# A change to a kernel

A Trainium2 kernel in raw Bass. Each change is traced through the code before it is run; then its result is given, and at the end why.

## The inputs

The reference program's inputs, by name, type and shape:

~~~text
x: float32 [64, 32, 256]
ctx_768: float32 [64, 257, 192]
L0_xattn_Wq: float32 [256, 256]
L0_xattn_bq: float32 [256]
L0_xattn_Wk: float32 [192, 256]
L0_xattn_bk: float32 [256]
L0_xattn_Wv: float32 [192, 256]
L0_xattn_bv: float32 [256]
L0_xattn_Wo: float32 [256, 256]
L0_xattn_bo: float32 [256]
L0_attn_Wq: float32 [256, 256]
L0_attn_bq: float32 [256]
L0_attn_Wk: float32 [256, 256]
L0_attn_bk: float32 [256]
L0_attn_Wv: float32 [256, 256]
L0_attn_bv: float32 [256]
L0_attn_Wo: float32 [256, 256]
L0_attn_bo: float32 [256]
L0_ffn_w_shared_in: float32 [256, 512]
L0_ffn_w_shared_out: float32 [256, 256]
L0_ffn_w1_shared: float32 [256, 512]
L0_ffn_w2: float32 [8, 256, 256]
L0_ffn_w_gate: float32 [256, 8]
L0_ffn_gate_bias: float32 [8]
~~~

## The kernel

This version passes the check below. Parts that the changes do not touch are left out, as marked.

~~~python
import concourse.bass as bass
from concourse import mybir
from contextlib import ExitStack
f32 = mybir.dt.float32
f32r = mybir.dt.float32r
ALU = mybir.AluOpType
ACT = mybir.ActivationFunctionType
AX = mybir.AxisListType
B, T, D = 64, 32, 256
S, C = 257, 192
H, HD = 16, 16
P = 128
TOK = B * T
NT = TOK // P
G = P // T
NG = B // G
HG = P // T
NHG = H // HG
DC = D // P
# ... lines 20 to 27 left out
def perceiver_kernel(nc, x, ctx, xwq, xbq, xwk, xbk, xwv, xbv, xwo, xbo, awq, abq, awk, abk, awv, abv,
                     awo, abo, w_in, w_out, w1, w2, w_gate, gate_bias, out):
    stack = ExitStack()
    with stack:
        def sb(name, shape, dt=f32, on=stack):
            return on.enter_context(nc.sbuf_tensor(name, shape, dt))
        def sem(name, on=stack):
            return on.enter_context(nc.semaphore(name))
        pb = stack.enter_context(nc.psum_tensor("pb", [P, 8, 512], f32))
# ... lines 37 to 42 stand in the diff
        W2l = sb("W2l", [P, NG, D], f32r)
        mean_var = sb("mean_var", [P, NT, 2])
        bnst = sb("bnst", [P, NT, 6])
        var_eps = sb("var_eps", [P, NT])
# ... lines 47 to 50 left out
        gate_b = sb("gate_b", [P, E])
        aw_raw = QT[:, 0, :].rearrange("p (k c n) -> p k c n", k=4, c=DC)
        wi_raw = QT[:, 1, :].rearrange("p (c k n) -> p c k n", c=DC, k=2)
# ... lines 54 to 59 stand in the diff
        cross = ExitStack()
        with cross:
            def sc(name, shape, dt=f32):
                return sb(name, shape, dt, cross)
            KVh = sc("KVh", [P, 2, 2, D], f32r)
            KVl = sc("KVl", [P, 2, 2, D], f32r)
            QTh = sc("QTh", [P, DC, TOK], f32r)
            QTl = sc("QTl", [P, DC, TOK], f32r)
            KL = sc("KL", [P, B, DC, 2], f32r)
# ... lines 69 to 75 stand in the diff
            ctx_in = [sem(f"ctx_in{k}", cross) for k in range(2)]
            ctx_v = ctx[:, 0:KT * P, :].rearrange("b (p t) c -> b p t c", t=KT)
            LOADS = 64
            def load_context(sp, n, k):
                for x in range(2):
                    src = ctx_v[n * 2 + x] if isinstance(n, int) else ctx_v[bass.ds(n * 2 + x, 1)].rearrange("a p t c -> p (a t) c")
                    sp.dma_start(CXl[k][:, x], src[:, :, 0:P]).then_inc(ctx_in[k], 16)
                    sp.dma_start(CXh[k][:, :, x], src[:, :, P:C]).then_inc(ctx_in[k], 16)
            pro = ExitStack()
            with pro:
# ... lines 86 to 95 left out
                shift = sp0("shift", [P, NT])
# ... lines 97 to 113 left out
                with nc.Block() as block:
# ... lines 115 to 128 left out
                    def _(pool):
# ... lines 130 to 141 left out
                        nc.gpsimd.affine_select(out=hrt[:], in_=ones[:, 0:64].rearrange("p (h d) -> p h d", d=16),
                                                compare_op=ALU.is_ge, fill=0.0, base=0,
                                                pattern=[[-T, 4], [0, 16]], channel_multiplier=1).then_inc(const_step, 1)
                        pool.wait_ge(const_step, 2)
                        nc.gpsimd.affine_select(out=head_mask[:], in_=hmt[:], compare_op=ALU.is_ge, fill=0.0,
                                                base=HD - 1, pattern=[[HD, 8]], channel_multiplier=-1)
                        for par in range(2):
                            o = head_rows[:, par, 64 * par:64 * par + 64].rearrange("p (h d) -> p h d", d=16)
                            last = nc.gpsimd.affine_select(out=o, in_=hrt[:], compare_op=ALU.is_ge, fill=0.0,
                                                           base=T - 1, pattern=[[T, 4], [0, 16]], channel_multiplier=-1)
                        last.then_inc(consts, 1)
                        for b in range(4):
                            t = slice(4 * b, 4 * b + 4)
                            pool.wait_ge(aggr, b + 1)
                            nc.gpsimd.tensor_scalar(var_eps[:, t], mean_var[:, t, 1], EPS, None, ALU.add).then_inc(eps_added, 1)
# ... lines 157 to 159 left out
                            nc.gpsimd.tensor_tensor(shift[:, t], mean_var[:, t, 0], rstd[:, t], ALU.mult).then_inc(shift_step, 1)
                            pool.wait_ge(shift_step, 2 * b + 1)
                            nc.gpsimd.tensor_scalar(shift[:, t], shift[:, t], -1.0, None, ALU.mult).then_inc(shift_step, 1)
# ... lines 163 to 208 left out
                    def _(dve):
# ... lines 210 to 230 left out
                        def split_q(b):
                            for co in range(DC):
                                dve.wait_ge(q_hi, 2 * b + co + 1)
                                nc.vector.scalar_tensor_tensor(QTl[:, co, 512 * b:512 * b + 512], pb[:, 4 + co, :], bq4[:, co:co + 1],
                                                               QTh[:, co, 512 * b:512 * b + 512].bitcast(f32),
                                                               ALU.add, ALU.subtract).then_inc(q_lo, 1)
# ... lines 237 to 270 left out
                        nc.vector.tensor_reduce(pair_mask[:], head_mask[:].rearrange("p (j e) -> p e j", e=2), AX.X, ALU.add)
                        nc.vector.tensor_reduce(stacked_id[:], ident[:].rearrange("p (b q) -> p q b", q=T), AX.X, ALU.add)
                        split_q(3)
                    @block.tensor
                    def _(pe):
# ... lines 276 to 285 left out
                        def project(b):
                            pe.wait_ge(xt_lo, 2 * b + 2)
                            for co in range(DC):
                                if b:
                                    pe.wait_ge(q_lo, 2 * b + co - 1)
                                cs = slice(co * P, co * P + P)
                                bs = slice(512 * b, 512 * b + 512)
# ... lines 293 to 311 left out
                        def last_token(v, bank, off):
                            for c in range(DC):
                                cs = slice(c * P, c * P + P)
# ... lines 315 to 326 left out
            TR = [sc(f"TR{k}", [P, 2, 3 * KT * P], f32r) for k in range(2)]
            KR = [sc(f"KR{k}", [P, DC, 2, 2, SP_], f32r) for k in range(2)]
            VR = [sc(f"VR{k}", [P, 2, KT, D]) for k in range(2)]
            QB = [sc(f"QB{k}", [P, 2, DC, HG, T], f32r) for k in range(2)]
            SC = [sc(f"SC{k}", [P, NHG, S]) for k in range(2)]
            PR = [sc(f"PR{k}", [P, NHG, S]) for k in range(2)]
            PTs = [sc(f"PTs{k}", [P, KT, NHG * P]) for k in range(2)]
            PL = sc("PL", [P, NHG, G])
            neg_max = [sc(f"neg_max{k}", [P, NHG]) for k in range(2)]
            sums = [sc(f"sums{k}", [P, NHG, 2]) for k in range(2)]
            recip = sc("recip", [P, NHG, G])
            RST, PST = sc("RST", [P, NHG * G, T]), sc("PST", [P, NHG * G, T])
            parts = [sc(f"part{k}", [P, DC * G, T]) for k in range(2)]
            w2raw = sc("w2raw", [P, D])
            names = ("t_done", "t_hi", "t_lo", "k_done", "k_hi", "k_lo", "q_ready", "key_ready", "v_done", "v_evac",
                     "s_done", "clipped", "neg_max_ready", "exp_done", "pl_copied", "pt_done", "pt_act",
                     "pt_dve", "pv_done", "recip_done", "rst_ready", "pst_ready", "rt_done", "fin_step", "o_free",
                     "w2_in", "w2_hi", "w2_lo", "pads", "k_crossed", "v_crossed", "pt_crossed")
            (t_done, t_hi, t_lo, k_done, k_hi, k_lo, q_ready, key_ready, v_done, v_evac, s_done, clipped,
             neg_max_ready, exp_done, pl_copied, pt_done, pt_act, pt_dve, pv_done, recip_done, rst_ready, pst_ready,
             rt_done, fin_step, o_free, w2_in, w2_hi, w2_lo, pads, k_crossed, v_crossed, pt_crossed) = (sem(n, cross) for n in names)
            psK, psP, psS, psO, psM = (pb[:, 0, :], pb[:, 1, :]), (pb[:, 2, :], pb[:, 3, :]), (pb[:, 4, :], pb[:, 5, :]), pb[:, 6, :], pb[:, 7, :]
# ... lines 349 to 355 stand in the diff
            def over_pairs(eng, step):
                for j in range(2):
                    step(0, j, j)
# ... lines 359 to 367 left out
            with nc.Block() as block:
                @block.sync
                def _(sp):
# ... lines 371 to 381 left out
                    sp.dma_start(gate_b[:], gate_bias.rearrange("(a n) -> a n", a=1).broadcast_to([P, E])).then_inc(raw_in, 16)
                    def step(i, j, p):
# ... lines 384 to 386 left out
                        if j == 0:
                            reach(sp, w2_lo, i)
                            src = w2_v[i] if isinstance(i, int) else w2_v[bass.ds(i, 1)].rearrange("a p n -> p (a n)")
                            sp.dma_start(w2raw[:], src).then_inc(w2_in, 16)
                    over_pairs(sp, step)
                @block.gpsimd
                def _(pool):
# ... lines 394 to 396 left out
                    def queries(b, k):
                        reach(pool, s_done, (b - 1) * 2)
                        for part, q in enumerate((QTh, QTl)):
                            src = q[:, :, bass.ds(b * T, T)].bitcast(f32).unsqueeze(2).broadcast_to([P, DC, HG, T])
                            msk = half_mask[:].unsqueeze(1).unsqueeze(3).broadcast_to([P, DC, HG, T])
                            last = nc.gpsimd.tensor_tensor(QB[k][:, part], src, msk, ALU.mult)
                        last.then_inc(q_ready, 1)
                    def last_keys(p, k):
                        reach(pool, s_done, (p - 1) * 4)
                        src = KL[:, bass.ds(p * 2, 2), :, :].bitcast(f32).rearrange("p x c h -> p c h x")
                        for c in range(DC):
                            last = nc.gpsimd.tensor_copy(KR[k][:, c, :, :, LAST:S].rearrange("p h x o -> p h (x o)"), src[:, c])
                        last.then_inc(key_ready, 1)
                    def last_probabilities(b, k, col):
                        pool.wait_ge(exp_done, (b + 1) * 4)
                        apart(pool)
                        nc.gpsimd.tensor_copy(PL[:, :, col], PR[k][:, :, LAST]).then_inc(pl_copied, 1)
                    def spread(i):
                        reach(pool, rt_done, i)
                        pool.wait_ge(recip_done, i * 2 + 2)
                        apart(pool)
                        sid = stacked_id[:].unsqueeze(1).broadcast_to([P, NHG * G, T])
                        nc.gpsimd.tensor_tensor(RST[:], sid, recip[:].rearrange("p g b -> p (g b)").unsqueeze(2).broadcast_to([P, NHG * G, T]),
                                                ALU.mult).then_inc(rst_ready, 1)
                        pool.wait_ge(pl_copied, i * 4 + 4)
                        nc.gpsimd.tensor_tensor(PST[:], sid, PL[:].rearrange("p g b -> p (g b)").unsqueeze(2).broadcast_to([P, NHG * G, T]),
# ... lines 423 to 425 left out
                    def step(i, j, p):
# ... lines 427 to 438 left out
                        if j == 1:
                            pool.wait_ge(w2_in, i * 16 + 16)
                            apart(pool)
                            nc.gpsimd.tensor_copy(W2h[:, bass.ds(i, 1), :], w2raw[:].unsqueeze(1)).then_inc(w2_hi, 1)
                            pool.wait_ge(w2_hi, i + 1)
                            apart(pool)
                            nc.gpsimd.tensor_tensor(W2l[:, bass.ds(i, 1), :], w2raw[:].unsqueeze(1),
                                                    W2h[:, bass.ds(i, 1), :].bitcast(f32), ALU.subtract).then_inc(w2_lo, 1)
# ... lines 447 to 450 left out
                def _(act):
# ... lines 452 to 466 left out
                    def exponentials(b, k, n, par, gs):
                        for g in gs:
# ... lines 469 to 475 left out
                            nc.scalar.activation(PR[k][:, g, :], SC[k][:, g, :], ACT.Exp, bias=neg_max[k][:, g:g + 1],
                                                 accum_out=sums[par][:, g, k:k + 1]).then_inc(exp_done, 1)
# ... lines 478 to 506 left out
                def _(dve):
# ... lines 508 to 510 left out
                    def keys_lo(n, k, c):
                        dve.wait_ge(k_hi, n * 2 + c + 1)
                        nc.vector.scalar_tensor_tensor(KR[k][:, c, 1, :, 0:LAST], psK[c].rearrange("p (x n) -> p x n", x=2), bk[:, c:c + 1],
                                                       KR[k][:, c, 0, :, 0:LAST].bitcast(f32), ALU.add, ALU.subtract).then_inc(k_lo, 1)
                    def clip(b, k, c):
                        dve.wait_ge(s_done, b * 2 + c + 1)
# ... lines 517 to 530 left out
                    def finish_first(i):
# ... lines 532 to 534 left out
                        nc.vector.tensor_tensor(parts[0][:].rearrange("p (c b) q -> p c b q", c=DC),
                                                psM[:, 0:DC * P].rearrange("p (c b q) -> p c b q", c=DC, b=G), vl, ALU.mult).then_inc(fin_step, 1)
                        dve.wait_ge(fin_step, i * 3 + 1)
                        nc.vector.scalar_tensor_tensor(parts[1][:], o[:, :, 0, :], pair_mask[:, 0:1], parts[0][:],
                                                       ALU.mult, ALU.add).then_inc(fin_step, 1)
                    def finish_second(i):
                        o = psO.rearrange("p (cb e q) -> p cb e q", e=2, q=T)
                        dve.wait_ge(fin_step, i * 3 + 2)
                        nc.vector.scalar_tensor_tensor(parts[0][:], o[:, :, 1, :], pair_mask[:, 1:2], parts[1][:],
                                                       ALU.mult, ALU.add).then_inc(fin_step, 1)
# ... lines 545 to 583 left out
                def _(pe):
# ... lines 585 to 597 left out
                    def keys(n, k, phase):
# ... lines 599 to 607 left out
                        for m, (w, t) in enumerate(PASSES):
                            for h in ((0, 1), (1, 0))[phase]:
                                c = h ^ phase
                                last = nc.tensor.matmul(psK[c][:, h * KT * P:h * KT * P + KT * P], KV[w][ROWS[h], 0, 1, c * P:c * P + P],
                                                        TR[k][ROWS[h], t, HIGH:HIGH + KT * P], start=False, stop=(phase, m) == (1, 2),
                                                        skip_group_check=True)
# ... lines 614 to 639 left out
                    def scores(b, x, n, k, c):
# ... lines 641 to 649 left out
                        last.then_inc(s_done, 1)
# ... lines 651 to 673 left out
                    def finish(i):
# ... lines 675 to 677 left out
                        for m, rst in enumerate((PST, RST)):
                            o = psM[:, m * DC * P:(m + 1) * DC * P].rearrange("p (c n) -> p c n", c=DC)
                            for par in range(2):
                                rhs = rst[:].rearrange("p (c e b) q -> p e c (b q)", c=DC, e=2)[:, par]
                                last = nc.tensor.matmul(o, head_rows[:, par, :], rhs, start=par == 0, stop=par == 1)
# ... lines 683 to 743 left out
        decay = sb("decay", [P, T])
        KTm = sb("KTm", [P, DC, TOK])
        V = OT[:].rearrange("p t c n -> p t (c n)")
        def split_mm(o, pairs, start=True, stop=True):
            n = len(pairs)
            for a, (lhs, rhs) in enumerate(pairs):
# ... lines 750 to 761 stand in the diff
        probT = sb("probT", [P, H, T])
        nmax, psum_, prec = (sb(n, [P, H]) for n in ("nmax", "psum_", "prec"))
        names = ("staged", "kb_ready", "s_done", "logit_ready", "nmax_ready", "shift_ready", "exp_done", "psum_ready",
                 "prec_ready", "prob_ready", "probT_ready", "pv_done", "even_ready", "both_ready", "o_hi", "o_lo",
                 "j_done", "x2_ready", "st_ready", "mv_ready", "ve_ready", "rs_ready", "xn_ready", "kt_done", "g_hi",
                 "g_lo", "lg_done", "l_done", "lg_read", "gneg_ready", "gexp_done", "th_done", "half_ready",
                 "hid_ready", "grec_ready", "gprob_ready", "top_ready", "idx_ready", "idf_ready", "hot0_ready", "hot_ready",
# ... lines 769 to 775 stand in the diff
        def scores(pe, t, k):
            wait(pe, "kb_ready", t * 2 + 2)
            wait(pe, "staged", t + 1)
# ... lines 779 to 787 stand in the diff
            wait(act, "pv_done", t - 1)
            nc.scalar.activation(QS[k][:], QT[:, :, bass.ds(t * P, P)], ACT.Copy)
            for b in range(G):
                r = slice(T * b, T * b + T)
                last = nc.scalar.activation(VM[k][r, b:b + 1, :], V[r, bass.ds(t, 1), :], ACT.Copy)
# ... lines 793 to 800 stand in the diff
        def shift(dve, t):
            wait(dve, "nmax_ready", t + 1)
            wait(dve, "exp_done", t)
            nc.vector.tensor_tensor(shifted[:], logit[:], nmax[:].unsqueeze(2).broadcast_to([P, H, T]),
                                    ALU.add).then_inc(F["shift_ready"], 1)
        def exponentials(act, t):
            wait(act, "shift_ready", t + 1)
            wait(act, "prob_ready", t)
            nc.scalar.activation(expo[:], shifted[:], ACT.Exp).then_inc(F["exp_done"], 1)
        def totals(dve, t):
            wait(dve, "exp_done", t + 1)
            nc.vector.tensor_reduce(psum_[:], expo[:], AX.X, ALU.add).then_inc(F["psum_ready"], 1)
            wait(dve, "psum_ready", t + 1)
            nc.vector.reciprocal(prec[:], psum_[:]).then_inc(F["prec_ready"], 1)
        def probabilities(pool, t):
            wait(pool, "prec_ready", t + 1)
            wait(pool, "probT_ready", t)
            nc.gpsimd.tensor_tensor(prob[:], expo[:], prec[:].unsqueeze(2).broadcast_to([P, H, T]),
# ... lines 819 to 823 left out
        NB = 4
        BW = TOK // NB
        blk = ExitStack()
        with blk:
# ... lines 828 to 835 left out
            (o_hi, o_lo, y_done, x1_ready, st_ready, mv_ready, ve_ready, rs_ready, xn_done, tr_done, tr_hi, tr_lo,
             p_done, p_evac, bq4_ready, cols_step) = (sem("a_" + n, blk) for n in (
                 "o_hi", "o_lo", "y_done", "x1_ready", "st_ready", "mv_ready", "ve_ready", "rs_ready", "xn_done",
# ... lines 839 to 841 left out
            ii = sb("ii", [P, G, T], mybir.dt.int32, blk)
            dist = [sb(f"dist{k}", [P, G, T], f32, blk) for k in range(4)]
# ... lines 844 to 847 left out
            with nc.Block() as block:
# ... lines 849 to 852 left out
                def over_blocks(eng, step):
                    step(0, True, False)
                    with eng.Fori(1, NB - 1) as k:
                        step(k, False, False)
                    step(NB - 1, False, True)
                @block.scalar
                def _(act):
                    def split_o(k):
                        act.wait_ge(y_done, k * 4)
                        for c in range(DC):
                            nc.scalar.activation(oh[:, c, :].rearrange("p (t n) -> p t n", n=P), OT[:, bass.ds(k * 4, 4), c, :], ACT.Identity,
                                                 bias=bcol[:, 0, c:c + 1]).then_inc(o_hi, 1)
                    def evacuate(k, outputs=range(6)):
                        act.wait_ge(bq4_ready, 1)
                        act.wait_ge(wi_lo, 2)
                        for m in outputs:
                            act.wait_ge(p_done, k * 6 + m + 1)
                            src = pb[:, 6 + m % 2, :]
                            if m < 2:
                                last = nc.scalar.activation(QT[:, m, bass.ds(k * BW, BW)], src, ACT.Identity,
                                                            bias=bq4[:, m:m + 1], scale=SCALE)
                            elif m < 4:
                                last = nc.scalar.activation(KTm[:, m - 2, bass.ds(k * BW, BW)], src, ACT.Identity,
# ... lines 876 to 914 left out
                def _(dve):
                    dve.wait_ge(raw_in, 16 * RAW_LOADS)
                    nc.vector.tensor_scalar(bq4[:], bcol[:, 1, :], SCALE, None, ALU.mult).then_inc(bq4_ready, 1)
                    def split_o(k):
                        for c in range(DC):
                            dve.wait_ge(o_hi, k * 2 + c + 1)
                            nc.vector.scalar_tensor_tensor(ol[:, c, :].rearrange("p (t n) -> p t n", n=P), OT[:, bass.ds(k * 4, 4), c, :],
                                                           bcol[:, 0, c:c + 1], oh[:, c, :].bitcast(f32).rearrange("p (t n) -> p t n", n=P),
                                                           ALU.add, ALU.subtract).then_inc(o_lo, 1)
# ... lines 924 to 936 left out
                    def step(k, first, last):
                        for t in range(4):
                            dve.wait_ge(y_done, k * 4 + t + 1)
                            nc.vector.tensor_tensor(X[:, bass.ds(k * 4 + t, 1), :], pb[:, t, 0:D].unsqueeze(1),
                                                    X[:, bass.ds(k * 4 + t, 1), :], ALU.add).then_inc(x1_ready, 1)
# ... lines 942 to 972 left out
                    def statistics(k, t):
                        dve.wait_ge(x1_ready, k * 4 + t + 1)
                        apart(dve)
                        nc.vector.bn_stats(st[:, t, :], X[:, bass.ds(k * 4 + t, 1), :].rearrange("p a n -> p (a n)")).then_inc(st_ready, 1)
# ... lines 977 to 983 left out
                def _(pool):
                    def step(k, first, last):
                        if last:
                            for c in range(DC):
                                pool.wait_ge(p_evac, 3 + c)
                                block_keys(0, 0, c).then_inc(F["kb_ready"], 1)
# ... lines 990 to 992 left out
                        apart(pool)
                        nc.gpsimd.tensor_scalar(ve[:], mv[:, :, 1], EPS, None, ALU.add).then_inc(ve_ready, 1)
# ... lines 995 to 999 left out
                    nc.gpsimd.iota(ii[:], pattern=[[T, G], [1, T]], base=0, channel_multiplier=-1).then_inc(dist_step, 1)
# ... lines 1001 to 1003 left out
                    nc.gpsimd.affine_select(out=dist[1][:], in_=dist[0][:], compare_op=ALU.is_ge, fill=MASKED, base=0,
                                            pattern=[[-T, G], [-1, T]], channel_multiplier=1).then_inc(dist_step, 1)
                    pool.wait_ge(dist_step, 3)
                    nc.gpsimd.affine_select(out=dist[2][:], in_=dist[1][:], compare_op=ALU.is_ge, fill=0.0, base=0,
                                            pattern=[[-T, G], [0, T]], channel_multiplier=1).then_inc(dist_step, 1)
                    pool.wait_ge(dist_step, 4)
                    nc.gpsimd.affine_select(out=dist[3][:], in_=dist[2][:], compare_op=ALU.is_ge, fill=0.0, base=T - 1,
                                            pattern=[[T, G], [0, T]], channel_multiplier=-1).then_inc(dist_step, 1)
# ... lines 1012 to 1018 left out
                    for c in range(DC):
                        block_keys(1, 1, c).then_inc(F["kb_ready"], 1)
                @block.tensor
                def _(pe):
# ... lines 1023 to 1029 left out
                    def project(k):
                        pe.wait_ge(aw_lo, 4)
                        pe.wait_ge(tr_lo, k * 2 + 2)
                        for m in range(6):
# ... lines 1034 to 1040 left out
                            else:
                                for h in range(2):
                                    ts = slice(P * (2 * (m - 4) + h), P * (2 * (m - 4) + h) + P)
# ... lines 1044 to 1046 left out
                    def step(k, first, last):
# ... lines 1048 to 1051 left out
                        for t in range(4):
                            if not first:
                                pe.wait_ge(x1_ready, k * 4 + t - 3)
                            ts = slice(P * t, P * t + P)
# ... lines 1056 to 1060 left out
                        for c in range(DC):
                            if first:
                                pe.wait_ge(aw_lo, c + 1)
                            else:
                                pe.wait_ge(tr_lo, k * 2 + c - 1)
                            for t in range(4):
                                pe.wait_ge(xn_done, k * 4 + t + 1)
                                mm = nc.tensor.transpose(pb[:, 4 + c, P * t:P * t + P], xnb[:, t, c * P:c * P + P], ident[:])
                            mm.then_inc(tr_done, 1)
                    over_blocks(pe, step)
                    pe.wait_ge(x1_ready, (NB - 1) * 4 + 1)
                    scores(pe, 0, 0)
                    project(NB - 1)
        fin = ExitStack()
        with fin:
            def sf(name, shape, dt=f32):
                return sb(name, shape, dt, fin)
            even2, both2 = sf("even2", [P, DC * G, T]), sf("both2", [P, DC * G, T])
# ... lines 1079 to 1092 left out
            def pipeline(eng, step):
                for s in (-1, 0, 1):
                    step(s, s % 2)
                with eng.Fori(1, (NT - 2) // 2) as m:
                    for par in range(2):
                        step(m * 2 + par, par)
                for s in range(NT - 2, NT + 1):
                    step(s, s % 2)
            def attends(s):
                return not isinstance(s, int) or s + 1 < NT
            def starts(s):
                return isinstance(s, int) and s == -1
            def prepares(s):
                return not isinstance(s, int) or s + 2 < NT
# ... lines 1107 to 1110 left out
            with nc.Block() as block:
                @block.sync
                def _(sp):
                    out_v = out.rearrange("b t d -> (b t) d").rearrange("(n p) d -> n p d", p=P)
                    with sp.Fori(0, NT) as t:
                        sp.wait_ge(F["tile_done"], t + 1)
                        sp.dma_start(out_v[bass.ds(t, 1)].rearrange("a p n -> p a n"), X[:, bass.ds(t, 1), :]).then_inc(F["stored"], 16)
                    sp.wait_ge(F["stored"], 16 * NT)
                @block.gpsimd
                def _(pool):
                    def add_unit2(t):
                        wait(pool, "weighted_ready", t * 2 + 1)
                        wait(pool, "tile_done", t)
                        nc.gpsimd.tensor_tensor(pair2[:], weighted[:, 0, 0], weighted[:, 0, 1], ALU.add).then_inc(F["pair_sum"], 1)
                    def add_unit4(t):
                        wait(pool, "weighted_ready", t * 2 + 2)
                        nc.gpsimd.tensor_tensor(pair4[:], weighted[:, 1, 0], weighted[:, 1, 1], ALU.add).then_inc(F["pair_sum"], 1)
                        wait(pool, "pair_sum", t * 2 + 2)
                        nc.gpsimd.tensor_tensor(pair4[:], pair2[:], pair4[:], ALU.add).then_inc(F["pairs_ready"], 1)
                        wait(pool, "pairs_ready", t + 1)
                        wait(pool, "acc_chain", t * ACC + ACC)
                        apart(pool)
                        xt = X[:, bass.ds(t, 1), :]
# ... lines 1134 to 1148 stand in the diff
                            wait(pool, "mv_ready", u + 1)
                            wait(pool, "xn_ready", u)
                            apart(pool)
                            nc.gpsimd.tensor_scalar(ve2[:], mv2[:, 1:2], EPS, None, ALU.add).then_inc(F["ve_ready"], 1)
# ... lines 1153 to 1157 left out
                def _(act):
                    def weigh(t, par, k):
# ... lines 1160 to 1164 left out
                        for h in range(2):
                            e = 2 * (m - 1) + h
                            last = nc.scalar.activation(weighted[:, k, h], pb[:, 6 + (m + par) % 2, D * h:D * h + D], ACT.Copy,
                                                        scale=gw[par][:, e:e + 1])
                        last.then_inc(F["weighted_ready"], 1)
                    def step(s, par):
                        u = s + 1
                        if hides(s):
                            wait(act, "kt_done", s + 1)
                            wait(act, "l_done", s * 2)
                            nc.scalar.activation(gh[:], psG[:, 0:D].rearrange("p (c t) -> p c t", c=DC), ACT.Copy).then_inc(F["g_hi"], 1)
                        if attends(s) and not starts(s):
# ... lines 1177 to 1184 left out
                        if prepares(s):
                            stage(act, s + 2, par)
                        if attends(s):
                            wait(act, "both_ready", u + 1)
                            wait(act, "j_done", u)
                            for c in range(DC):
                                last = nc.scalar.activation(o2h[:, c, :].rearrange("p (b q) -> p b q", b=G), both2[:, G * c:G * c + G, :],
                                                            ACT.Identity, bias=bcol[:, 3, c:c + 1])
                            last.then_inc(F["o_hi"], 1)
                        if hides(s):
# ... lines 1195 to 1197 left out
                            nc.scalar.activation(HTh[par][:], psG.rearrange("p (a c t) -> p a c t", a=2, c=DC), ACT.Copy).then_inc(F["ht_hi"], 1)
                        if expands(s):
                            weigh(s - 1, 1 - par, 0)
                        if expands(s):
                            weigh(s - 1, 1 - par, 1)
                    pipeline(act, step)
                @block.vector
                def _(dve):
                    def accumulate(t, par, m, halves=(0, 1)):
                        xt = X[:, bass.ds(t, 1), :]
                        wait(dve, "ex_done", t * 5 + m + 1)
                        bank = 6 + (m + par) % 2
                        if m == 0:
                            wait(dve, "x2_ready", t + 1)
                            nc.vector.tensor_tensor(xt, pb[:, bank, 0:D].unsqueeze(1), xt, ALU.add).then_inc(F["acc_chain"], 1)
                            return
                        wait(dve, "gw_ready", t + 1)
                        for h in halves:
                            e = 2 * (m - 1) + h
                            wait(dve, "acc_chain", t * ACC + m + h)
                            nc.vector.scalar_tensor_tensor(xt, pb[:, bank, D * h:D * h + D].unsqueeze(1), gw[par][:, e:e + 1], xt,
                                                           ALU.mult, ALU.add).then_inc(F["acc_chain"], 1)
                    def silu_half(s, a):
                        wait(dve, "th_done", s * 2 + a + 1)
                        nc.vector.scalar_tensor_tensor(half[:, a, :], th[:, a, :], 1.0, pb[:, 4 + a, 0:HID], ALU.add, ALU.mult).then_inc(F["half_ready"], 1)
# ... lines 1223 to 1228 left out
                    def step(s, par):
                        u, po = s + 1, 1 - par
                        if hides(s):
# ... lines 1232 to 1239 stand in the diff
                            totals(dve, u)
                        if expands(s):
                            accumulate(s - 1, po, 1)
                        if hides(s):
                            wait(dve, "lg_done", s + 1)
                            wait(dve, "gexp_done", s)
                            nc.vector.tensor_tensor(lg[:], psG[:, 0:E], gate_b[:], ALU.add).then_inc(F["lg_read"], 1)
                            wait(dve, "lg_read", s + 1)
                            nc.vector.tensor_reduce(gneg[:], lg[:], AX.X, ALU.max, negate=True).then_inc(F["gneg_ready"], 1)
                        if attends(s) and not starts(s):
                            turn(dve, u)
                        if hides(s):
# ... lines 1252 to 1259 left out
                            apart(dve)
                            nc.vector.max(top8[:], gprob[:]).then_inc(F["top_ready"], 1)
                            hidden(s, 1)
                        if attends(s):
                            wait(dve, "pv_done", u + 1)
                            o = psO2.rearrange("p (cb e q) -> p cb e q", e=2, q=T)
                            nc.vector.tensor_scalar(even2[:], o[:, :, 0, :], pair_mask[:, 0:1], None, ALU.mult).then_inc(F["even_ready"], 1)
                        if hides(s):
                            wait(dve, "top_ready", s + 1)
                            apart(dve)
                            nc.vector.max_index(idx[:], top8[:], gprob[:]).then_inc(F["idx_ready"], 1)
                        if attends(s):
                            wait(dve, "even_ready", u + 1)
                            wait(dve, "o_hi", u)
                            nc.vector.scalar_tensor_tensor(both2[:], o[:, :, 1, :], pair_mask[:, 1:2], even2[:], ALU.mult, ALU.add).then_inc(F["both_ready"], 1)
# ... lines 1275 to 1279 left out
                        if attends(s):
                            wait(dve, "o_hi", u + 1)
                            for c in range(DC):
                                last = nc.vector.scalar_tensor_tensor(o2l[:, c, :].rearrange("p (b q) -> p b q", b=G), both2[:, G * c:G * c + G, :],
                                                                      bcol[:, 3, c:c + 1], o2h[:, c, :].bitcast(f32).rearrange("p (b q) -> p b q", b=G),
                                                                      ALU.add, ALU.subtract)
                            last.then_inc(F["o_lo"], 1)
                        if hides(s):
                            wait(dve, "hot0_ready", s + 1)
                            nc.vector.scalar_tensor_tensor(hot[:], cols[:], idf[:, 1:2], hot0[:], ALU.is_equal, ALU.add).then_inc(F["hot_ready"], 1)
                            wait(dve, "ht_hi", s + 1)
                            nc.vector.tensor_tensor(HTl[par][:].rearrange("p a c t -> p (a c t)"), psG, HTh[par][:].bitcast(f32).rearrange("p a c t -> p (a c t)"),
# ... lines 1292 to 1295 left out
                            nc.vector.tensor_tensor(gw[par][:], hot[:], gprob[:], ALU.mult).then_inc(F["gw_ready"], 1)
                        if expands(s):
                            accumulate(s - 1, po, 3, (0,))
                        if attends(s):
                            wait(dve, "j_done", u + 1)
                            xu = X[:, bass.ds(u, 1), :]
                            nc.vector.tensor_tensor(xu, psJ[:, 0:D].unsqueeze(1), xu, ALU.add).then_inc(F["x2_ready"], 1)
                            wait(dve, "x2_ready", u + 1)
                            apart(dve)
                            nc.vector.bn_stats(st2[:], xu.rearrange("p a n -> p (a n)")).then_inc(F["st_ready"], 1)
                            wait(dve, "st_ready", u + 1)
                            apart(dve)
                            nc.vector.bn_aggr(mv2[:], st2[:]).then_inc(F["mv_ready"], 1)
                        if prepares(s):
                            masked(dve, s + 2)
                        if expands(s):
                            accumulate(s - 1, po, 3, (1,))
                        if attends(s):
                            wait(dve, "rs_ready", u + 1)
                            wait(dve, "kt_done", u)
# ... lines 1316 to 1321 stand in the diff
                    def experts(t, par, units):
                        wait(pe, "ht_lo", t + 1)
                        for m in units:
                            name, freed = (("acc_chain", t * ACC), ("weighted_ready", t * 2), ("acc_chain", t * ACC + 1),
                                           ("acc_chain", t * ACC + 3), ("weighted_ready", t * 2 + 1))[m]
                            wait(pe, name, freed)
                            bank = 6 + (m + par) % 2
                            if m == 0:
                                last = split_mm(pb[:, bank, 0:D], [((HTh[par][:, 0, c], HTl[par][:, 0, c]), (WSh[:, c], WSl[:, c])) for c in range(DC)])
                            else:
                                last = split_mm(pb[:, bank, :].rearrange("p (e n) -> p e n", e=2),
                                                [((HTh[par][:, 1, c], HTl[par][:, 1, c]),
                                                  (W2h[:, 4 * (m - 1) + c:4 * m:2, :], W2l[:, 4 * (m - 1) + c:4 * m:2, :])) for c in range(DC)])
                            last.then_inc(F["ex_done"], 1)
                    def step(s, par):
                        u, po = s + 1, 1 - par
                        if hides(s):
                            wait(pe, "xn_ready", s + 1)
                            wait(pe, "ht_lo", s)
                            for c in range(DC):
                                last = nc.tensor.transpose(psG[:, P * c:P * c + P], xn2[:, P * c:P * c + P], ident[:])
# ... lines 1343 to 1345 left out
                        if hides(s):
                            wait(pe, "g_lo", s + 1)
                            split_mm(psG[:, 0:E], [((gh[:, c], gl[:, c]), (WGh[:, c], WGl[:, c])) for c in range(DC)]).then_inc(F["lg_done"], 1)
# ... lines 1349 to 1351 left out
                        if attends(s):
                            wait(pe, "probT_ready", u + 1)
                            wait(pe, "both_ready", u)
                            for b in range(G):
# ... lines 1356 to 1362 stand in the diff
                            last.then_inc(F["pv_done"], 1)
                        if expands(s):
                            experts(s - 1, po, (2,))
                        if hides(s):
                            wait(pe, "hid_ready", s * 2 + 2)
                            wait(pe, "lg_read", s + 1)
                            for a in range(2):
                                for c in range(DC):
                                    o = (a * DC + c) * P
                                    last = nc.tensor.transpose(psG[:, o:o + P], hid[:, a, P * c:P * c + P], ident[:])
# ... lines 1373 to 1375 left out
                        if attends(s):
                            wait(pe, "o_lo", u + 1)
                            wait(pe, "x2_ready", u)
                            split_mm(psJ[:, 0:D], [((o2h[:, c], o2l[:, c]), (AWh[:, 3, c, :], AWl[:, 3, c, :])) for c in range(DC)], stop=False)
                            nc.tensor.matmul(psJ[:, 0:D], ones_row[:], bias_rows[:, 1, :], start=False, stop=True).then_inc(F["j_done"], 1)
                        if prepares(s):
                            scores(pe, s + 2, par)
# ... lines 1383 to 1408 left out
~~~

## The check

Each version is built for the chip and then run in the instruction-level simulator with its race detector on. The run must end, and the outputs must be finite and agree with the reference within bounds. A version can fail by a data race, a semaphore race, a deadlock, NaN or inf, wrong values, a read of memory that it has not written, or a refusal by the build. The simulator fills memory that was never written with NaN and refuses most reads of bytes that still belong to an earlier tile.

## Change 1, to the kernel above

~~~diff
--- before.py
+++ after.py
@@ -37,6 +37,7 @@
         ident = sb("ident", [P, P])
         head_mask = sb("head_mask", [P, 8])
         pair_mask = sb("pair_mask", [P, 2])
+        half_mask = sb("half_mask", [P, HG])
         X = sb("X", [P, NT, D])
         OT = sb("OT", [P, NT, DC, P])
         W2h = sb("W2h", [P, NG, D], f32r)
@@ -54,6 +55,7 @@
         xwo_raw = sb("xwo_raw", [P, DC, D])
         brow_raw = sb("brow_raw", [33, 2, D])
         raw_in = sem("raw_in")
+        ROWS = (slice(0, 64), slice(64, P))
         RAW_LOADS = 16
         def apart(eng):
             eng.nop(nofuse=True)
@@ -69,7 +71,6 @@
             VLT = sc("VLT", [P, DC, B])
             bk = sc("bk", [P, DC])
             stacked_id = sc("stacked_id", [P, T])
-            half_mask = sc("half_mask", [P, HG])
             head_rows = sc("head_rows", [P, 2, P])
             CXl = [sc(f"CXl{k}", [P, 2, KT, P]) for k in range(2)]
             CXh = [sc(f"CXh{k}", [P, KT, 2, C - P]) for k in range(2)]
@@ -349,7 +350,6 @@
             psT = pb[:, 0:2, :].rearrange("p a n -> p (a n)")[:, 0:3 * KT * P]
             w2_v = w2.rearrange("e (c p) n -> (e c) p n", p=P)
             LOW, HIGH = slice(0, 2 * KT * P), 2 * KT * P
-            ROWS = (slice(0, 64), slice(64, P))
             def reach(eng, s, value):
                 if not isinstance(value, int) or value > 0:
                     eng.wait_ge(s, value)
@@ -750,12 +750,12 @@
                 for m, (p, q) in enumerate(((0, 0), (0, 1), (1, 0))):
                     last = nc.tensor.matmul(o, lhs[p], rhs[q], start=start and (a, m) == (0, 0), stop=stop and (a, m) == (n - 1, 2))
             return last
-        KB = [sb(f"KB{k}", [P, DC, G, 8, T]) for k in range(2)]
+        KB = [sb(f"KB{k}", [P, DC, G, HG, T]) for k in range(2)]
         VM = [sb(f"VM{k}", [P, G, D]) for k in range(2)]
         cols, cols_i = sb("cols", [P, E]), sb("cols_i", [P, E], mybir.dt.int32)
         def block_keys(t, k, c):
-            src = KTm[:, c, bass.ds(t * P, P)].rearrange("p (b q) -> p b q", b=G).unsqueeze(2).broadcast_to([P, G, 8, T])
-            msk = head_mask[:].unsqueeze(1).unsqueeze(3).broadcast_to([P, G, 8, T])
+            src = KTm[:, c, bass.ds(t * P, P)].rearrange("p (b q) -> p b q", b=G).unsqueeze(2).broadcast_to([P, G, HG, T])
+            msk = half_mask[:].unsqueeze(1).unsqueeze(3).broadcast_to([P, G, HG, T])
             return nc.gpsimd.tensor_tensor(KB[k][:, c], src, msk, ALU.mult)
         QS = [sb(f"QS{k}", [P, DC, P]) for k in range(2)]
         logit, shifted, expo, prob = (sb(n, [P, H, T]) for n in ("logit", "shifted", "expo", "prob"))
@@ -769,7 +769,9 @@
                  "gw_ready", "m_done", "ht_hi", "ht_lo", "ex_done", "acc_chain", "weighted_ready", "pair_sum",
                  "pairs_ready", "tile_done", "stored")
         F = {n: sem("f_" + n) for n in names}
-        psS2, psO2, psJ, psG = pb[:, 0, :], pb[:, 1, :], pb[:, 2, :], pb[:, 3, :]
+        psO2, psJ, psG = pb[:, 1, :], pb[:, 2, 0:D], pb[:, 3, :]
+        psS2 = (pb[:, 0, 0:D], pb[:, 2, D:2 * D])
+        both_halves = pb[:, 0:5, :].rearrange("p a n -> p (a n)").rearrange("p (r x) -> p r x", r=2)[:, :, 0:D]
         def wait(eng, name, value):
             if not isinstance(value, int) or value > 0:
                 eng.wait_ge(F[name], value)
@@ -779,9 +781,10 @@
             wait(pe, "logit_ready", t)
             for c in range(DC):
                 for b in range(G):
-                    last = nc.tensor.matmul(psS2[T * b:T * b + T, 256 * c:256 * c + 256], QS[k][:, c, T * b:T * b + T],
-                                            KB[k][:, c, b].rearrange("p h q -> p (h q)"), start=c == 0, stop=c == DC - 1,
-                                            skip_group_check=True)
+                    for r in range(2):
+                        last = nc.tensor.matmul(psS2[r][T * b:T * b + T, P * c:P * c + P], QS[k][ROWS[r], c, T * b:T * b + T],
+                                                KB[k][ROWS[r], c, b].rearrange("p h q -> p (h q)"), start=c == 0, stop=c == DC - 1,
+                                                skip_group_check=True)
             last.then_inc(F["s_done"], 1)
         def stage(act, t, k):
             wait(act, "s_done", t - 1)
@@ -793,8 +796,8 @@
             last.then_inc(F["staged"], 1)
         def masked(dve, t):
             wait(dve, "s_done", t + 1)
-            nc.vector.tensor_tensor(logit[:], psS2.rearrange("p (h k) -> p h k", h=H),
-                                    decay[:].unsqueeze(1).broadcast_to([P, H, T]), ALU.add).then_inc(F["logit_ready"], 1)
+            nc.vector.tensor_tensor(logit[:].rearrange("p (r h) k -> p r h k", r=2), both_halves.rearrange("p r (h k) -> p r h k", k=T),
+                                    decay[:].unsqueeze(1).unsqueeze(1).broadcast_to([P, 2, H // 2, T]), ALU.add).then_inc(F["logit_ready"], 1)
         def row_max(dve, t):
             wait(dve, "logit_ready", t + 1)
             nc.vector.tensor_reduce(nmax[:], logit[:], AX.X, ALU.max, negate=True).then_inc(F["nmax_ready"], 1)
@@ -1134,15 +1137,16 @@
                         nc.gpsimd.tensor_tensor(xt, xt, pair4[:].unsqueeze(1), ALU.add).then_inc(F["tile_done"], 1)
                     def step(s, par):
                         u = s + 1
-                        if prepares(s) and not starts(s):
-                            wait(pool, "s_done", u)
-                            block_keys(s + 2, par, 0).then_inc(F["kb_ready"], 1)
+                        if attends(s) and not starts(s):
+                            wait(pool, "shift_ready", u + 1)
                         if not isinstance(s, int) or s >= 2:
                             add_unit4(s - 2)
                         if attends(s) and not starts(s):
                             probabilities(pool, u)
                         if prepares(s) and not starts(s):
-                            block_keys(s + 2, par, 1).then_inc(F["kb_ready"], 1)
+                            wait(pool, "s_done", u)
+                            for c in range(DC):
+                                block_keys(s + 2, par, c).then_inc(F["kb_ready"], 1)
                         if expands(s):
                             add_unit2(s - 1)
                         if attends(s):
@@ -1232,8 +1236,6 @@
                             wait(dve, "g_hi", s + 1)
                             nc.vector.tensor_tensor(gl[:], psG[:, 0:D].rearrange("p (c t) -> p c t", c=DC), gh[:].bitcast(f32),
                                                     ALU.subtract).then_inc(F["g_lo"], 1)
-                        if attends(s) and not starts(s):
-                            shift(dve, u)
                         if expands(s):
                             accumulate(s - 1, po, 0)
                         if attends(s) and not starts(s):
@@ -1316,6 +1318,7 @@
                             nc.vector.tensor_scalar(xn2[:].unsqueeze(1), xu, mv2[:, 0:1], rs2[:], ALU.subtract, ALU.mult).then_inc(F["xn_ready"], 1)
                         if prepares(s):
                             row_max(dve, s + 2)
+                            shift(dve, s + 2)
                     pipeline(dve, step)
                 @block.tensor
                 def _(pe):
@@ -1356,7 +1359,7 @@
                                 for c in range(DC):
                                     o = (c * G + b) * 64
                                     for jj in range(4):
-                                        h0 = c * 8 + 2 * jj
+                                        h0 = jj // 2 * 8 + c * 4 + jj % 2 * 2
                                         last = nc.tensor.matmul(psO2[32 * jj:32 * jj + 32, o:o + 64], VM[po][:, b, c * P + 32 * jj:c * P + 32 * jj + 32],
                                                                 probT[:, h0:h0 + 2, :].rearrange("p h q -> p (h q)"), start=(b, c) == (0, 0),
                                                                 stop=(b, c) == (G - 1, DC - 1), skip_group_check=True)
~~~

### Trace

1. Hunks in diff order.
 - `half_mask` [P,4] f32 moves from `cross` to the outer stack.
 - `ROWS` moves to the outer scope.
 - `KB` shrinks from 8 heads to `HG`=4. `block_keys` now uses `half_mask`.
 - `psJ` becomes bank 2, columns 0:256. `psS2` becomes a pair: bank 0 columns 0:256 and bank 2 columns 256:512. `both_halves` is a view over banks 0 to 4.
 - `scores` runs two K=64 matmuls per (c,b), one per half.
 - `masked` reads `both_halves` into `logit`, with heads reordered.
 - Pool `step` gains a `shift_ready` wait, and both `block_keys` calls now come after `probabilities`.
 - DVE `shift(u)` moves to `shift(s + 2)` after `row_max`.
 - `h0` in the probability-value matmul is remapped.

2. `half_mask` and `ROWS`. Is `half_mask` alive when `block_keys` reads it? The reads are in the block holding `block_keys(0, 0, c)` and in the final pipeline, both after `cross` closes. The outer allocation keeps the bytes. The write is in omitted lines under the same name, and `queries` already consumed the tensor in `cross`. `ROWS` is two Python slices bound before `keys` and `scores`. Space: `half_mask` takes 16 B, while each `KB` goes from 2·4·8·32·4 = 8192 B to 4096 B, so the total falls.

3. Head arithmetic. `queries` uses `half_mask` as [P,HG] over the 4 heads within a 64-row half, each head 16 rows. `KB[ROWS[r], c, b]` is 64 rows by 4·32 = 128 columns, and `QS[k][ROWS[r], c, 32b:32b+32]` is 64 by 32. The output is 32 partitions by 128 columns at `P*c`. Original head 8c+4r+h lands in half r, column 128c+32h. `both_halves` flattens 5·512 = 2560 into two rows of 1280: row 0 starts at bank 0 column 0, and row 1 at 1280 = bank 2 (1024) + 256. That matches `psS2[1]`. So `logit` head index is 8r+4c+h.

4. Does `h0` follow? For c=1, jj=3 the original head is 8+6=14, so r=1, h=2, giving 8+4+2=14. The new `h0` is 3//2·8 + 4 + 2 = 14. For c=0, jj=2 the original head is 4, so r=1, h=0, giving 8. The formula gives 8. For c=1, jj=0 the original head is 8, giving 4. The formula gives 4. Pairs stay adjacent. The softmax stages work per head, and `decay` is broadcast over all heads. The values are right.

5. Accumulate bits. `start=c == 0` clears the bits of the bank × quadrant. The c=1 matmul has other columns and no start, so it overwrites clear bits. Does this spoil `psJ`? The `psJ` group is the split_mm followed at once by the bias matmul with `stop=True`, and `scores` comes after in PE order. The Trainium skill's PSUM page says clearing bits leaves data. Conversely, a `psJ` start clears bits only after scores are complete. The two row halves target banks 0 and 2, so different row tiles never share a bank. Closed.

6. DVE operand legality. `masked` has one PSUM input and an SBUF broadcast, each [P,2,8,32] in fp32. The PSUM access stays on partition dim 0. Legal.

7. `shift` move. The old range was s=0..14, u=1..15. The new `shift(s + 2)` runs for s=-1..13, tiles 1..15. `shift(s+2)` waits for `exp_done` ≥ s+2, meaning the exponentials of tile s+1, which Act issues in step s after `shift_ready` s+2 from DVE step s-1. For s=-1 it waits for tile 0's exponentials; tile 0's shift lies outside the changed lines both before and after. `nmax` and `logit` have their readers earlier on DVE, and `shift` waits on `nmax_ready` t+1. No cycle is visible.

8. Pool order. Step s waits for `shift_ready` u+1, met at the end of DVE step s-1. `probabilities(u)` waits for `prec_ready`, which DVE gives in `totals(dve, u)` early in step s. Then `wait(pool, "s_done", u)` covers the old reader of `KB[par]`, tile s. Two increments per tile give `kb_ready` 2(s+2)+2. PE's `scores(s+2)` is at the end of its step, and none of these needs it. No deadlock.

9. First use of bank 2 by scores. In the block before, `pe.wait_ge(x1_ready, (NB - 1) * 4 + 1)` covers only tile 0's read of bank 0, while tile 2's output was in `pb[:, 2, 0:D]`. Can DVE still be reading bank 2? The last PE step's transposes wait `xn_done` k*4+t+1 for t up to 3. The statistics behind that wait `x1_ready` k*4+t+1, so all four evacuations precede. Closed by `pe.wait_ge(xn_done, k * 4 + t + 1)`.

10. Bank 2 in the pipeline. PE issues `nc.tensor.matmul(psJ[:, 0:D], ... stop=True).then_inc(F["j_done"], 1)`, then directly `if prepares(s): scores(pe, s + 2, par)`. DVE does `wait(dve, "j_done", u + 1)` and reads `psJ[:, 0:D]` in bank 2 on all 128 partitions, incrementing `x2_ready`. What holds the scores matmuls, which now write bank 2 columns 256:512, until that read ends?

11. The waits in `scores` are `kb_ready` 2t+2, `staged` t+1 and `logit_ready` t. For s=-1, t=1:
 - `kb_ready` 4 came from the earlier block's four increments.
 - `staged` 2 comes from Act's `stage(act, s + 2, par)`, which precedes Act's `o_hi`, itself before `o_lo` and `j_done`.
 - `logit_ready` 1 belongs to tile 0.
None involves `x2_ready` 1. For s=5, t=7: `kb_ready` 16 comes from Pool after `probabilities(6)`, `staged` 8 precedes `o_hi`, and `logit_ready` 7 is `masked(6)` in DVE step 4. Again nothing needs `x2_ready` 7. The only `x2_ready` wait near is `wait(pe, "x2_ready", u)`, for the previous tile before `psJ` is written. At s=13, t=15 the same holds.

12. So the DVE read of bank 2 and the PE write of bank 2 both become ready around `j_done`, unordered. The bytes are disjoint, but the PSUM page states that two engines on one bank × quadrant collide even at disjoint columns. Each b writes one quadrant, so every quadrant the DVE reads is hit. Formerly `psS2` was bank 0 and `psJ` bank 2, so no such wait was needed.

13. Opposite direction: can the next `psJ` write meet `masked`'s read of bank 2? It waits for `o_lo` u+1, which DVE gives in the next step after `masked`. Closed.

14. Ranking. Heads, bits, space and waits close. The fault is step 12: from s=-1 on, `scores` writes bank 2 with no order against the `psJ` read. The forecast is a PSUM bank conflict, reported as a race. The remaining doubt is whether disjoint columns in one bank count in the detector.

Verdict before the run: it fails with a data race (chance of passing: 27 in 100).

### Result

The version failed with a data race.

~~~text
PsumBankConflict: PSUM bank conflict (core 0): DVE READ(pb) and the earlier PE WRITE(pb) both use PSUM bank 2, partitions 0-31, and nothing orders them: the earlier instruction is PE instruction #5515 and engine DVE is only synchronized with PE instructions through #5505.
Prior Instruction I-4682 :  PE Matmult out=[dt.float32@pb_set+1408:[[4096, 32], [1, 128]]] in=[dt.float32@KB1_set+66048:[[1024, 64], [1, 128]], dt.float32@QS1_set+16512:[[256, 64], [1, 32]]] start_tensor_calc=False stop_tensor_calc=True tile_size=(64, 32) tile_position=(64, 0) 
Current Instruction I-4056 : DVE TensorTensor wait:S[f_j_done]>=1 out=[dt.float32@X_set:[[4096, 128], [1, 256]]] in=[dt.float32@pb_set+1024:[[4096, 128], [1, 256]], dt.float32@X_set:[[4096, 128], [1, 256]]] op=AluOpType.add  update:S[f_x2_ready]++1
~~~

## Trying a fix

Step 12 found this fault. Offset 1408 is column 384 of bank 2: the `KB1` scores write for c=1, half 1, b=0. The DVE instruction is tile 0's `psJ` read at 1024. The PE must wait for that read's `x2_ready` increment before `scores`.

~~~diff
--- before.py
+++ after.py
@@ -1383,4 +1383,5 @@
                             nc.tensor.matmul(psJ[:, 0:D], ones_row[:], bias_rows[:, 1, :], start=False, stop=True).then_inc(F["j_done"], 1)
                         if prepares(s):
+                            wait(pe, "x2_ready", u + 1)
                             scores(pe, s + 2, par)
                         if expands(s):
~~~

For tile 1 the PE now waits for `x2_ready` 1, and for every later tile for u + 1, so each bank 2 read ends first. The new risk is a deadlock: before that read the DVE needs `ex_done` for expert unit 3, whose PE call is left out. It likely stands before `psJ`, beside the other units. The strided two-bank read in `masked` may also show a fault that was hidden. Chance of passing: 82 in 100.

The patched version passed the check.

The run confirms that ordering `scores` after `x2_ready` u + 1 clears the conflict and that the feared deadlock does not occur; it was not made on a chip. The patch cures the fault and keeps the change whole. It gives up the overlap of the bank 0 half of the scores with the `psJ` read. Waiting for `x2_ready` t inside `scores` would serve as well. The placement of expert unit 3 was a guess at left-out lines.

## Why change 1 failed

The deciding rule is on the Trainium skill's PSUM page: two engines may not use one bank × quadrant at once, even at disjoint columns. It measures an error status and mostly wrong reads, so a chip is exposed too. Before the change all scores stayed in bank 0, away from `psJ` in bank 2, so `j_done` alone was enough for the DVE read.

The trace in hindsight. Steps 10 to 12 decided it, and they hold. The message confirms the first instance, tile 0's read against tile 1's scores, and settles step 14's doubt: disjoint columns of one bank do count. It does not show the later trips, s=5 and s=13, but the wait in the patched version covers them too.

Step 5's "different row tiles never share a bank" holds only among the scores. The `psJ` matmuls of `split_mm` contract over all 128 rows and also write bank 2, where the half 1 scores run from the 64-row tile at row 64. Before the patch none of the waits between the `psJ` matmuls and the scores issued after them covered those `psJ` matmuls, and its `x2_ready` wait now separates them.

Step 8 places `scores` at the end of the PE step, but the patch's last context line shows an `if expands(s):` after it. Step 2's writer of `half_mask`, step 7's place of the exponentials on Act and part of step 9's chain to `xn_done` rest on left-out lines.

To carry over. When a change moves a matmul output into a PSUM bank that already holds another result, check that waits order it against every DVE or ScalarE access of that bank and quadrant, even in other columns. The producer's completion semaphore alone does not cover the evacuation.
